# Causal masking of the score maxima moved from TensorE to VectorE, with SBUF reclaimed by aliasing start-up buffers and a shorter ring of kept rows

A Trainium2 kernel in raw Bass, reviewed for correctness before it was run.

## The reference

~~~python
import numpy as np
import jax
import jax.numpy as jnp
def _softmax(x, axis=-1):
    return jax.nn.softmax(x, axis=axis)
def _gelu(x):
    return jax.nn.gelu(x, approximate=True)
def _silu(x):
    return jax.nn.silu(x)
def _sigmoid(x):
    return jax.nn.sigmoid(x)
def _layernorm(x, axis=-1, eps=1e-05):
    m = jnp.mean(x, axis=axis, keepdims=True)
    v = jnp.var(x, axis=axis, keepdims=True)
    return (x - m) / jnp.sqrt(v + eps)
def _scatter_add(tgt, idx, src, axis=0):
    return tgt.at[idx].add(src)
def _segment_sum(src, seg, n):
    return jax.ops.segment_sum(src, seg, n)
kernel_name = 'mk_macaron_d1_jaxref_r8_e9f776'
def setup_inputs(seed: int=0):
    np.random.seed(seed)
    _w = jnp.asarray
    def _L0_attn_setup():
        import jax, jax.numpy as jnp
        import numpy as np
        DILATION_RATE = 4
        SEGMENT_SIZE = 64
        key = jax.random.key(seed)
        x = jax.random.normal(key, (4, 1024, 128), dtype=jnp.float32)
        return {'x': x}
    _L0_attn_in = _L0_attn_setup()
    def _L0_ffn_setup():
        import jax, jax.numpy as jnp
        import numpy as np
        B, S, D, H, E, K, F = (1, 128, 128, 16, 8, 2, 512)
        def layernorm(x, g, b, eps=1e-05):
            m = x.mean(-1, keepdims=True)
            v = ((x - m) ** 2).mean(-1, keepdims=True)
            return (x - m) * jax.lax.rsqrt(v + eps) * g + b
        key = jax.random.key(seed)
        ks = jax.random.split(key, 8)
        n = lambda k, shape, sc: jax.random.normal(k, shape, dtype=jnp.float32) * sc
        return {'x': n(ks[0], (B, S, D), 1.0), 'w_qkv': n(ks[1], (D, 3 * D), D ** (-0.5)), 'w_o': n(ks[2], (D, D), D ** (-0.5)), 'g1': jnp.ones((D,), jnp.float32), 'b1': jnp.zeros((D,), jnp.float32), 'wg': n(ks[3], (D, E), D ** (-0.5)), 'w1': n(ks[4], (E, D, F), D ** (-0.5)), 'bb1': jnp.zeros((E, F), jnp.float32), 'w2': n(ks[5], (E, F, D), F ** (-0.5)), 'bb2': jnp.zeros((E, D), jnp.float32), 'g2': jnp.ones((D,), jnp.float32), 'b2': jnp.zeros((D,), jnp.float32)}
    _L0_ffn_in = _L0_ffn_setup()
    _d = {'L0_attn_x': _L0_attn_in['x'], 'L0_ffn_w_qkv': _L0_ffn_in['w_qkv'], 'L0_ffn_w_o': _L0_ffn_in['w_o'], 'L0_ffn_g1': _L0_ffn_in['g1'], 'L0_ffn_b1': _L0_ffn_in['b1'], 'L0_ffn_wg': _L0_ffn_in['wg'], 'L0_ffn_w1': _L0_ffn_in['w1'], 'L0_ffn_bb1': _L0_ffn_in['bb1'], 'L0_ffn_w2': _L0_ffn_in['w2'], 'L0_ffn_bb2': _L0_ffn_in['bb2'], 'L0_ffn_g2': _L0_ffn_in['g2'], 'L0_ffn_b2': _L0_ffn_in['b2']}
    _x0 = _d['L0_attn_x']
    _d['L0_attn_x'] = jax.random.normal(jax.random.fold_in(jax.random.key(seed), 1), (16, 256, 128), dtype=_x0.dtype)
    del _x0
    return _d
def reference(L0_attn_x, L0_ffn_w_qkv, L0_ffn_w_o, L0_ffn_g1, L0_ffn_b1, L0_ffn_wg, L0_ffn_w1, L0_ffn_bb1, L0_ffn_w2, L0_ffn_bb2, L0_ffn_g2, L0_ffn_b2):
    def _L0_attn_ref(x):
        import jax, jax.numpy as jnp
        import numpy as np
        DILATION_RATE = 4
        SEGMENT_SIZE = 64
        r, seg = (DILATION_RATE, SEGMENT_SIZE)
        B, S, D = x.shape
        n = S // r
        g = n // seg
        scale = 1.0 / jnp.sqrt(jnp.asarray(D, dtype=x.dtype))
        xs = x.reshape(B, g, seg, r, D)
        scores = jnp.einsum('bgqrd,bgkrd->brgqk', xs, xs) * scale
        probs = jax.nn.softmax(scores, axis=-1)
        out = jnp.einsum('brgqk,bgkrd->bgqrd', probs, xs)
        return out.reshape(B, S, D) / r
    def _L0_ffn_ref(x, w_qkv, w_o, g1, b1, wg, w1, bb1, w2, bb2, g2, b2):
        import jax, jax.numpy as jnp
        import numpy as np
        B, S, D, H, E, K, F = (1, 128, 128, 16, 8, 2, 512)
        def layernorm(x, g, b, eps=1e-05):
            m = x.mean(-1, keepdims=True)
            v = ((x - m) ** 2).mean(-1, keepdims=True)
            return (x - m) * jax.lax.rsqrt(v + eps) * g + b
        b, s, d = x.shape
        hd = d // H
        qkv = x @ w_qkv
        q, k, v = jnp.split(qkv, 3, axis=-1)
        to_heads = lambda t: t.reshape(b, s, H, hd).transpose(0, 2, 1, 3)
        q, k, v = (to_heads(q), to_heads(k), to_heads(v))
        scores = jnp.einsum('bhqd,bhkd->bhqk', q, k) / jnp.sqrt(jnp.float32(hd))
        causal = jnp.tril(jnp.ones((s, s), bool))
        scores = jnp.where(causal, scores, jnp.finfo(scores.dtype).min)
        attn = jax.nn.softmax(scores, axis=-1)
        o = jnp.einsum('bhqk,bhkd->bhqd', attn, v)
        o = o.transpose(0, 2, 1, 3).reshape(b, s, d) @ w_o
        h = layernorm(x + o, g1, b1)
        probs = jax.nn.softmax(h @ wg, axis=-1)
        topv, topi = jax.lax.top_k(probs, K)
        topv = topv / topv.sum(-1, keepdims=True)
        w = (topv[..., None] * jax.nn.one_hot(topi, E, dtype=h.dtype)).sum(-2)
        h1 = jax.nn.gelu(jnp.einsum('bsd,edf->ebsf', h, w1) + bb1[:, None, None, :])
        y = jnp.einsum('ebsf,efd->ebsd', h1, w2) + bb2[:, None, None, :]
        moe = jnp.einsum('ebsd,bse->bsd', y, w)
        return layernorm(h + moe, g2, b2)
    x = L0_attn_x
    x = x + 0.5 * _L0_ffn_ref(_layernorm(x, axis=-1), L0_ffn_w_qkv, L0_ffn_w_o, L0_ffn_g1, L0_ffn_b1, L0_ffn_wg, L0_ffn_w1, L0_ffn_bb1, L0_ffn_w2, L0_ffn_bb2, L0_ffn_g2, L0_ffn_b2)
    x = x + _L0_attn_ref(_layernorm(x, axis=-1))
    x = x + 0.5 * _L0_ffn_ref(_layernorm(x, axis=-1), L0_ffn_w_qkv, L0_ffn_w_o, L0_ffn_g1, L0_ffn_b1, L0_ffn_wg, L0_ffn_w1, L0_ffn_bb1, L0_ffn_w2, L0_ffn_bb2, L0_ffn_g2, L0_ffn_b2)
    return x
_drawn_inputs = setup_inputs
def setup_inputs(seed=0):
    import zlib
    import numpy as np
    out = dict(_drawn_inputs(seed))
    spreads = {'L0_ffn_g1': (1.0, 0.2),
     'L0_ffn_b1': (0.0, 0.1),
     'L0_ffn_bb1': (0.0, 0.303),
     'L0_ffn_bb2': (0.0, 0.1),
     'L0_ffn_g2': (1.0, 0.2),
     'L0_ffn_b2': (0.0, 0.1)}
    factors = {}
    for name, (base, spread) in spreads.items():
        noise = np.random.default_rng([zlib.crc32(name.encode()), seed]).standard_normal(out[name].shape)
        drawn = base * np.exp(spread * noise) if base else spread * noise
        out[name] = jnp.asarray(drawn.astype(out[name].dtype))
    for name, factor in factors.items():
        out[name] = (out[name] * factor).astype(out[name].dtype)
    return out
~~~

## The kernel before

This version passed the check below.

Parts that the change does not touch are left out, as marked.

~~~python
from contextlib import ExitStack
import concourse.bass as bass
from concourse import mybir
ALU = mybir.AluOpType
ACT = mybir.ActivationFunctionType
AX = mybir.AxisListType
F32 = mybir.dt.float32
BF16 = mybir.dt.bfloat16
U32 = mybir.dt.uint32
I32 = mybir.dt.int32
P = 128
SEQS, S, D = 16, 256, 128
HEADS, HD = 16, 8
E, F = 8, 512
RATE = 4
CHUNKS = SEQS // 2
TOK = 2 * S
TT = TOK // P
FC = F // P
GROUPS = 4
EPS = 1e-5
MASKED = -1e30
SLOT = 32
JOBS = 2 * CHUNKS
SETS = JOBS // 2
SET_TT = 2 * TT
TILES = (2 * SET_TT * P + E * (P - 1)) // P
BATCH = 3
BATCHES = -(-TILES // BATCH)
HALVES = 4 * JOBS
RING = 4
PROBS = 3
WEIGHTS = 6
KEPT = 6
ACTS = 4
ROW = 2 * F + FC + D
def batch_tiles(q):
    return range(BATCH * q, min(BATCH * q + BATCH, TILES))
SLOTS = ("scores_0", "first_c", "turn_tiles", "second_a", "misc_1", "exps_0", "weigh_last", "second_b", "scores_1",
         "misc_2", "second_c", "exps_1", "weigh_0", "first_a", "misc_3", "first_b", "end")
FIRST_HALF, LAST_HALF = -9, HALVES + 26
def make_order():
    at = {(half, slot): [] for half in range(FIRST_HALF, LAST_HALF + 1) for slot in SLOTS}
    def put(half, slot, *pieces):
        at[half, slot].extend(pieces)
    for n in range(2 * JOBS):
        for h in range(2):
            half, j = 2 * n + h, 2 * h
            put(half - 2, "scores_0", ("scores", n, j))
            put(half - 2, "scores_1", ("scores", n, j + 1))
            put(half, "exps_0", ("exps", n, j))
            put(half, "exps_1", ("exps", n, j + 1))
# ... lines 53 to 74 left out
    for s in range(SETS):
# ... lines 76 to 92 left out
        for c in range(2):
# ... lines 94 to 102 left out
            else:
# ... lines 104 to 110 left out
                put(half + 1, "end", ("long_values", m, 1))
    return [p for half in range(FIRST_HALF, LAST_HALF + 1) for slot in SLOTS for p in at[half, slot]]
ORDER = make_order()
IN_RING = ("turn", "project", "values", "shift", "weigh", "rows", "merge", "attn_out", "turn_mid", "route", "rank",
           "turn_tiles", "first", "second", "long_turn", "long_scores", "long_values")
RING_NO = {p: n for n, p in enumerate(p for p in ORDER if p[0] in IN_RING)}
QUAD_NO = {p: n for n, p in enumerate(p for p in ORDER if p[0] in ("scores", "exps"))}
EXP_NO = {p: n for n, p in enumerate(p for p in ORDER if p[0] == "exps")}
def build(nc, x, w_qkv, w_o, g1, b1, wg, w1, bb1, w2, bb2, g2, b2, out):
    x_tiles = x.rearrange("(c q) (h p) d -> c p (q h) d", q=2, p=P)
    out_tiles = out.rearrange("(c q) (h p) d -> c p (q h) d", q=2, p=P)
    parts = nc.dram_tensor("query_key_parts", [2, 2, P, TOK], F32, kind="Internal").ap()
    packed = nc.dram_tensor("expert_weights", [E * P, ROW], F32, kind="Internal").ap()
    packed_of = packed.rearrange("(e p) n -> e p n", e=E)
    sorted_h = [nc.dram_tensor(f"sorted_rows{i}", [TILES * P, D], F32, kind="Internal").ap() for i in range(2)]
    sorted_y = [nc.dram_tensor(f"sorted_outputs{i}", [TILES * P, D], F32, kind="Internal").ap() for i in range(2)]
    with ExitStack() as ctx:
        def sb(name, shape, dt=F32):
            return ctx.enter_context(nc.sbuf_tensor(name, shape, dt))
        def sem(name):
            return ctx.enter_context(nc.semaphore(name))
        def sems(name, n):
            return [sem(f"{name}{i}") for i in range(n)]
        wqkv, wo, wgate = sb("wqkv", [P, 3 * D]), sb("wo", [P, D]), sb("wgate", [P, E])
        bb1_rows, bb1_t = sb("bb1_rows", [E * FC, P]), sb("bb1_t", [P, E * FC])
        g1_row, b1_row = sb("g1_row", [P, D]), sb("b1_row", [P, D])
        g2_row, b2_row = sb("g2_row", [P, D]), sb("b2_row", [P, D])
        g2_half, b2_half = sb("g2_half", [P, D]), sb("b2_half", [P, D])
        ident, ident_bf, causal = sb("ident", [P, P]), sb("ident_bf", [P, P], BF16), sb("causal", [P, P], BF16)
        before_bf, ones_bf = sb("before_bf", [P, P], BF16), sb("ones_bf", [P, P], BF16)
        row_of = sb("row_of", [P, SLOT])
        expert_no, steps_of = sb("expert_no", [P, E]), sb("steps_of", [P, E])
        tile_start, tiles_before = sb("tile_start", [P, TILES]), sb("tiles_before", [P, E, E])
        phase_of = sb("phase_of", [P, RATE])
        zeros = sb("zeros", [P, D])
        xs = sb("xs", [P, CHUNKS * TT, D])
        xn = sb("xn", [P, 4, TT, D])
        xn_t = sb("xn_t", [P, TOK])
        qk = sb("qk", [P, 2, TOK])
        q4, k4 = sb("q4", [P, 2, GROUPS, TOK]), sb("k4", [P, 2, GROUPS, TOK])
        q4s = sb("q4s", [P, 2, GROUPS, S])
        values = sb("values", [P, 2, TT, HEADS, SLOT])
        probs = sb("probs", [P, PROBS, 4, 3 * P])
        part_max = sb("part_max", [P, 3, 4, GROUPS])
        shift_cols = sb("shift_cols", [P, 2, 4, SLOT])
        attn_t = sb("attn_t", [P, 2, GROUPS, S])
        denom = sb("denom", [P, 2, HEADS])
        attn, attn_feat = sb("attn", [P, TT, D]), sb("attn_feat", [P, TOK])
        stats, moments = sb("stats", [P, 4, TT, 6]), sb("moments", [P, 4, TT, 2])
        var_eps, rstd, power = sb("var_eps", [P, 4, TT]), sb("rstd", [P, 4, TT]), sb("power", [P, TT])
        h_rows = sb("h_rows", [P, KEPT, TT, D])
        h_t = attn_feat
        logits = sb("logits", [P, TT, E])
        top8, top8_at = sb("top8", [P, TT, 8]), sb("top8_at", [P, TT, 8], U32)
        top_at = sb("top_at", [P, 2, TT])
        gap, gap_exp, gate_den = sb("gap", [P, TT]), sb("gap_exp", [P, TT]), sb("gate_den", [P, TT])
        gates = sb("gates", [P, 8, 2, TT])
        chosen = sb("chosen", [P, 2, 2, SET_TT, E])
        chosen_bf = sb("chosen_bf", [P, 2, SET_TT + 1, E], BF16)
        steps, tiles_e = sb("steps", [P, E, E]), sb("tiles_e", [P, E])
        bases, base_e = sb("bases", [P, E, E]), sb("base_e", [P, E])
        places, place_of = sb("places", [P, SET_TT, E]), sb("place_of", [P, 2, SET_TT, E])
        place_f, place = sb("place_f", [P, 2, SET_TT]), sb("place", [P, 2, 2 * SET_TT], U32)
        passed, expert_f = sb("passed", [1, TILES, E - 1]), sb("expert_f", [1, TILES])
        expert_at = sb("expert_at", [1, 2, TILES], I32)
        tile_rows = sb("tile_rows", [P, 2, BATCH, D])
        tile_t = sb("tile_t", [P, 2, BATCH, P])
        weights = sb("weights", [P, WEIGHTS, ROW])
        act = sb("act", [P, ACTS, FC, P])
        tile_y = sb("tile_y", [P, 2, BATCH, D])
        picked = sb("picked", [P, 2, 2, TT, D])
        end_rows = sb("end_rows", [P, 2, TT, D])
        long_xn = sb("long_xn", [P, TT, 132])
        long_xn_t = sb("long_xn_t", [P, TOK])
        long_e = sb("long_e", [P, 2, 2, S])
        long_rec = sb("long_rec", [P, TT])
        ps_quad = ctx.enter_context(nc.psum_tensor("ps_quad", [P, 4, 512], F32))
        ps_ring = ctx.enter_context(nc.psum_tensor("ps_ring", [P, RING, 512], F32))
        small_in, x_in = sem("small_in"), sems("x_in", CHUNKS)
        const_dve, const_pool = sem("const_dve"), sem("const_pool")
        bias_turned, bias_ready, packed_in = sem("bias_turned"), sem("bias_ready"), sem("packed_in")
        zeroed = sem("zeroed")
        ring_full, ring_free = sem("ring_full"), sems("ring_free", RING)
        pair_full, pair_free = sems("pair_full", 2), sems("pair_free", 2)
# ... lines 195 to 220 left out
        def pair_used(eng, piece, a):
            eng.wait_ge(pair_full[a], QUAD_NO[piece] + 1)
        def pair_emptied(eng, piece, a):
            eng.wait_ge(pair_free[a], QUAD_NO[piece] + 1)
        NORM, MID, END, LONG = range(4)
        def chunk_rows(m):
            return xs[:, TT * (m % CHUNKS):TT * (m % CHUNKS) + TT, :]
        def tile_no(s, t):
            return TILES * s + t
        def batch_no(s, q):
            return BATCHES * s + q
        def tile_of(k):
            return k // TILES, k % TILES
        SMALL = 8
        PACKED = 3 + E
        CONSTANTS_POOL = 4
        CONSTANTS_DVE = 3
        block = ctx.enter_context(nc.Block())
        @block.sync
        def _(sp):
            sp.dma_start(xs[:, 0:TT, :], x_tiles[0]).then_inc(x_in[0], 16)
            sp.dma_start(wqkv[:, :], w_qkv).then_inc(small_in, 16)
            sp.dma_start(wo[:, :], w_o).then_inc(small_in, 16)
            sp.dma_start(wgate[:, :], wg).then_inc(small_in, 16)
            sp.dma_start(bb1_rows[:, :], bb1.rearrange("e (c p) -> (e c) p", p=P)).then_inc(small_in, 16)
            for row, given in ((g1_row, g1), (b1_row, b1), (g2_row, g2), (b2_row, b2)):
                sp.dma_start(row[:, :], given.rearrange("(a n) -> a n", a=1).broadcast_to([P, D])
                             ).then_inc(small_in, 16)
            for c in range(1, CHUNKS):
                sp.dma_start(xs[:, TT * c:TT * (c + 1), :], x_tiles[c]).then_inc(x_in[c], 16)
            def pack():
                sp.dma_start(packed_of[:, :, 0:F], w1).then_inc(packed_in, 16)
                for e in range(E):
                    sp.dma_start(packed_of[e, :, F:2 * F].rearrange("p (c n) -> p c n", c=FC),
                                 w2[e].rearrange("(c p) n -> p c n", p=P)).then_inc(packed_in, 16)
                sp.dma_start(packed_of[:, :, 2 * F + FC:ROW], bb2.unsqueeze(1).broadcast_to([E, P, D])
                             ).then_inc(packed_in, 16)
                sp.wait_ge(bias_ready, 1)
                sp.dma_start(packed_of[:, :, 2 * F:2 * F + FC].rearrange("e p c -> p e c"),
                             bb1_t[:, :].rearrange("p (e c) -> p e c", e=E)).then_inc(packed_in, 16)
                sp.wait_ge(const_pool, CONSTANTS_POOL)
                for i in range(2):
                    sp.dma_start(sorted_h[i].rearrange("(t p) d -> p t d", p=P),
                                 zeros[:, :].unsqueeze(1).broadcast_to([P, TILES, D])).then_inc(zeroed, 16)
            def spread(m, which):
                rows = parts[m % 2, which]
                into = (q4, k4)[which]
                freed(sp, ("project", m, which))
                sp.dma_start(rows, qk[:, which, :]).then_inc(parts_out[which], 16)
                if m >= 2:
                    if which:
                        pair_used(sp, ("exps", 2 * m - 3, GROUPS - 1), 1)
                    else:
                        freed(sp, ("shift", 2 * m - 3))
                elif m == 0 and which:
                    sp.wait_ge(const_dve, CONSTANTS_DVE)
                    sp.wait_ge(const_pool, CONSTANTS_POOL)
                sp.wait_ge(parts_out[which], 16 * (m + 1))
                of_head = rows.rearrange("(j i d) t -> i d j t", j=GROUPS, i=4)
                for i in range(4):
                    sp.dma_start(into[32 * i + 4:32 * i + 4 + HD, m % 2, :, :], of_head[i]
# ... lines 282 to 285 left out
                n = batch_no(s, q)
                if n >= 2:
                    freed(sp, ("turn_tiles", (n - 2) // BATCHES, (n - 2) % BATCHES))
                k = len(batch_tiles(q))
                sp.dma_start(tile_rows[:, n % 2, 0:k, :],
                             sorted_h[s % 2][BATCH * q * P:(BATCH * q + k) * P, :].rearrange("(t p) d -> p t d", p=P)
                             ).then_inc(tiles_in[n % 2], 16)
            def load_weights(s, t):
                if t == 0:
                    sp.wait_ge(places_ready, s + 1)
                if (s, t) == (0, 0):
                    sp.wait_ge(packed_in, 16 * PACKED)
                k = tile_no(s, t)
                if k >= WEIGHTS:
                    freed(sp, ("second",) + tile_of(k - WEIGHTS))
                row = sp.value_load(expert_at[0:1, s % 2, t:t + 1], min_val=0, max_val=(E - 1) * P)
                sp.dma_start(weights[:, k % WEIGHTS, :], packed[bass.ds(row, P), :]
                             ).then_inc(weights_in[k % WEIGHTS], 16)
            def store_tiles(s, q):
                n = batch_no(s, q)
                sp.wait_ge(tile_y_ready, n + 1)
                k = len(batch_tiles(q))
                sp.dma_start(sorted_y[s % 2][BATCH * q * P:(BATCH * q + k) * P, :].rearrange("(t p) d -> p t d", p=P),
                             tile_y[:, n % 2, 0:k, :]).then_inc(tile_y_out[n % 2], 16)
            def store(c):
                sp.wait_ge(result_ready, CHUNKS + c + 1)
                sp.dma_start(out_tiles[c], chunk_rows(c)).then_inc(stored, 16)
            pieces = {"spread": spread, "load_tiles": load_tiles, "load_weights": load_weights,
                      "store_tiles": store_tiles, "store": store}
            for kind, *at in ORDER:
                if kind in pieces:
                    pieces[kind](*at)
                if (kind, *at) == ("spread", 1, 0):
                    pack()
            sp.wait_ge(stored, 16 * CHUNKS)
        @block.tensor
        def _(pe):
# ... lines 323 to 328 left out
            def project(m, which):
                use = ("project", m, which)
                freed(pe, ("turn", m))
                take(pe, use)
                pe.matmul(bank(use), wqkv[:, which * D:(which + 1) * D], xn_t[:, :], start=True, stop=True
                          ).then_inc(ring_full, 1)
            def project_values(m):
                use = ("values", m)
                take(pe, use)
                for tt in range(TT):
                    mm = pe.matmul(bank(use)[:, tt * P:(tt + 1) * P], xn_t[:, tt * P:(tt + 1) * P],
                                   wqkv[:, 2 * D:3 * D], start=True, stop=True)
                mm.then_inc(ring_full, 1)
            def scores(n, j):
                m, at, par = n // 2, n % 2 * S, n // 2 % 2
                if j == 0 and n % 2 == 0:
                    for which in range(2):
                        pe.wait_ge(parts_in[which][par], 64 * (m // 2 + 1))
                no = QUAD_NO["scores", n, j]
                for a in range(2):
                    if no:
                        pe.wait_ge(pair_free[a], no)
                    for i in (2 * a, 2 * a + 1):
                        rows = slice(32 * i, 32 * i + SLOT)
                        pe.matmul(ps_quad[:, i, 0:S], q4[rows, par, j, at + P:at + S], k4[rows, par, j, at:at + S],
                                  start=True, stop=True, tile_position=(32 * i, 0))
                    for i in (2 * a, 2 * a + 1):
                        rows = slice(32 * i, 32 * i + SLOT)
                        pe.matmul(ps_quad[:, i, S:3 * P], q4[rows, par, j, at:at + P], k4[rows, par, j, at:at + P],
                                  start=False, stop=True, tile_position=(32 * i, 0), skip_group_check=True)
                for a in range(2):
                    for i in (2 * a, 2 * a + 1):
                        mm = pe.matmul(ps_quad[:, i, P:3 * P], ident_bf[:, :],
                                       causal[:, :].unsqueeze(1).broadcast_to([P, 2, P]), start=False, stop=True,
                                       skip_group_check=True)
                    mm.then_inc(pair_full[a], 1)
            def shift(n):
                use = ("shift", n)
                pe.wait_ge(shift_ready, n + 1)
                take(pe, use)
                for qt in range(2):
                    mm = pe.transpose(bank(use)[:, qt * P:(qt + 1) * P],
                                      shift_cols[:, qt, :, :].rearrange("p i r -> p (i r)"), ident[:, :])
                mm.then_inc(ring_full, 1)
            def exps(n, j):
                at, par = n % 2 * S, n // 2 % 2
                if j == 0:
                    freed(pe, ("shift", n))
                for a in range(2):
                    pe.wait_ge(pair_free[a], QUAD_NO["exps", n, j])
                    for i in (2 * a, 2 * a + 1):
                        rows = slice(32 * i, 32 * i + SLOT)
                        pe.matmul(ps_quad[:, i, 0:P], k4[rows, par, j, at + P:at + S], q4s[rows, n % 2, j, P:S],
                                  start=True, stop=True, tile_position=(32 * i, 0))
                    for i in (2 * a, 2 * a + 1):
                        rows = slice(32 * i, 32 * i + SLOT)
                        mm = pe.matmul(ps_quad[:, i, P:3 * P], k4[rows, par, j, at:at + P], q4s[rows, n % 2, j, :],
                                       start=True, stop=True, tile_position=(32 * i, 0))
                    mm.then_inc(pair_full[a], 1)
            def weigh(n, j):
                use, par, b = ("weigh", n, j), n // 2 % 2, n % 2
                r = EXP_NO["exps", n, j] % PROBS
                if j == 0 and b == 0:
# ... lines 392 to 481 left out
            def long_turn(c):
# ... lines 483 to 485 left out
                for tt in range(TT):
                    mm = pe.transpose(bank(use)[:, tt * P:(tt + 1) * P], long_xn[:, tt, 0:D], ident[:, :])
                mm.then_inc(ring_full, 1)
            def long_scores(c, b):
# ... lines 490 to 492 left out
                for kt in range(2):
                    mm = pe.matmul(bank(use)[:, kt * S:(kt + 1) * S],
                                   long_xn_t[:, b * S + kt * P:b * S + (kt + 1) * P],
                                   long_xn_t[:, b * S:(b + 1) * S], start=True, stop=True)
                mm.then_inc(ring_full, 1)
            def long_values(c, b):
                use = ("long_values", c, b)
                pe.wait_ge(long_masked, 2 * c + b + 1)
                take(pe, use)
                for qt in range(2):
                    for kt in range(2):
                        mm = pe.matmul(bank(use)[:, qt * S:qt * S + D + 1],
                                       long_e[:, b, kt, qt * P:(qt + 1) * P], long_xn[:, 2 * b + kt, 0:D + 1],
                                       start=(kt == 0), stop=(kt == 1))
                mm.then_inc(ring_full, 1)
            pe.wait_ge(small_in, 16 * SMALL)
            pe.wait_ge(const_pool, CONSTANTS_POOL)
            pe.wait_ge(const_dve, CONSTANTS_DVE)
            pe.transpose(ps_quad[:, 0, 0:E * FC], bb1_rows[:, :], ident[0:E * FC, 0:E * FC]).then_inc(bias_turned, 1)
            pe.wait_ge(bias_ready, 1)
            pieces = {"turn": turn, "project": project, "values": project_values, "scores": scores, "shift": shift,
                      "exps": exps, "weigh": weigh, "rows": rows, "merge": merge, "attn_out": attn_out,
                      "turn_mid": turn_mid, "route": route, "rank": rank, "turn_tiles": turn_tiles, "first": first,
                      "second": second, "long_turn": long_turn, "long_scores": long_scores,
                      "long_values": long_values}
            for kind, *at in ORDER:
                if kind in pieces:
                    pieces[kind](*at)
        @block.scalar
        def _(sc):
            def turn(m):
                if m:
                    full(sc, ("values", m - 1))
                full(sc, ("turn", m))
                sc.activation(xn_t[:, :], bank(("turn", m)), ACT.Copy).then_inc(free_sem(("turn", m)), 1)
            def project(m, which):
                if which:
                    if m:
                        sc.wait_ge(parts_out[which], 16 * m)
                    full(sc, ("project", m, which))
                    sc.activation(qk[:, which, :], bank(("project", m, which)), ACT.Copy
                                  ).then_inc(free_sem(("project", m, which)), 1)
            def exps(n, j):
                r = EXP_NO["exps", n, j]
                if r >= PROBS:
                    before = r - PROBS
                    full(sc, ("weigh", before // GROUPS, before % GROUPS))
                for a in range(2):
                    pair_used(sc, ("exps", n, j), a)
                    sc.activation(probs[:, r % PROBS, 2 * a:2 * a + 2, :], ps_quad[:, 2 * a:2 * a + 2, 0:3 * P], ACT.Exp,
                                  scale=HD ** -0.5).then_inc(pair_free[a], 1)
            def weigh(n, j):
                use = ("weigh", n, j)
                if n >= 2 and j == 0:
                    full(sc, ("rows", n - 2, 1))
                full(sc, use)
                sc.activation(attn_t[:, n % 2, j, :], bank(use)[:, 0:S], ACT.Copy).then_inc(free_sem(use), 1)
            def merge(m):
                if m:
                    full(sc, ("route", m - 1))
                full(sc, ("merge", m))
                sc.activation(attn_feat[:, :], bank(("merge", m)), ACT.Copy).then_inc(free_sem(("merge", m)), 1)
            def gate(m):
                sc.wait_ge(gap_ready, m + 1)
                sc.activation(gap_exp[:, :], gap[:, :], ACT.Exp).then_inc(gap_exp_ready, 1)
            def turn_tiles(s, q):
# ... lines 559 to 563 left out
                k = len(batch_tiles(q))
                sc.activation(tile_t[:, n % 2, 0:k, :].rearrange("p t k -> p (t k)"), bank(use)[:, 0:k * P], ACT.Copy
                              ).then_inc(free_sem(use), 1)
            def first(s, t):
# ... lines 568 to 570 left out
                full(sc, use)
                for f in range(FC):
                    ins = sc.activation(act[:, k % ACTS, f, :], bank(use)[:, f * P:(f + 1) * P], ACT.Gelu_apprx_tanh,
                                        bias=weights[:, k % WEIGHTS, 2 * F + f:2 * F + f + 1])
                ins.then_inc(free_sem(use), 1)
            def long_turn(c):
                if c:
                    full(sc, ("long_scores", c - 1, 1))
                full(sc, ("long_turn", c))
                sc.activation(long_xn_t[:, :], bank(("long_turn", c)), ACT.Copy).then_inc(free_sem(("long_turn", c)), 1)
            def long_scores(c, b):
                use = ("long_scores", c, b)
                if c:
                    full(sc, ("long_values", c - 1, b))
                full(sc, use)
                sc.activation(long_e[:, b, :, :].rearrange("p k q -> p (k q)"), bank(use), ACT.Exp, scale=D ** -0.5
                              ).then_inc(free_sem(use), 1)
            sc.wait_ge(small_in, 16 * SMALL)
            sc.activation(g2_half[:, :], g2_row[:, :], ACT.Copy, scale=0.5)
            sc.activation(b2_half[:, :], b2_row[:, :], ACT.Copy, scale=0.5)
            sc.wait_ge(bias_turned, 1)
            sc.activation(bb1_t[:, :], ps_quad[:, 0, 0:E * FC], ACT.Copy).then_inc(bias_ready, 1)
            pieces = {"turn": turn, "project": project, "exps": exps, "weigh": weigh, "merge": merge, "gate": gate,
                      "turn_tiles": turn_tiles, "first": first, "long_turn": long_turn, "long_scores": long_scores}
            for kind, *at in ORDER:
                if kind in pieces:
                    pieces[kind](*at)
        @block.vector
        def _(dve):
            count = [0]
            def step(ins):
                count[0] += 1
                ins.then_inc(dve_done, 1)
            def settle():
                dve.wait_ge(dve_done, count[0])
            def statistics(which, rows_of):
                for tt in range(TT):
                    ins = dve.bn_stats(stats[:, which, tt, :], rows_of(tt))
                step(ins)
                settle()
                for tt in range(TT):
                    ins = dve.bn_aggr(moments[:, which, tt, :], stats[:, which, tt, :])
                step(ins)
                settle()
                dve.tensor_scalar(var_eps[:, which, :], moments[:, which, :, 1], EPS, None, ALU.add
                                  ).then_inc(var_ready[which], 1)
            def normalise(which, n, to, rows_of):
# ... lines 618 to 640 left out
                                    ).then_inc(free_sem(("project", m, which)), 1)
            def project_values(m):
                use = ("values", m)
                if m >= 2:
                    full(dve, ("weigh", 2 * m - 3, GROUPS - 1))
                full(dve, use)
                dve.tensor_copy(values[:, m % 2, :, :, 0:HD],
                                bank(use).rearrange("p (t h d) -> p t h d", t=TT, h=HEADS)).then_inc(free_sem(use), 1)
            def scores(n, j):
                for a in range(2):
                    heads = slice(2 * a, 2 * a + 2)
                    pair_used(dve, ("scores", n, j), a)
                    dve.tensor_reduce(part_max[:, :, heads, j].rearrange("p c i -> p i c"),
                                      ps_quad[:, heads, 0:3 * P].rearrange("p i (c k) -> p i c k", c=3), AX.X, ALU.max
                                      ).then_inc(pair_free[a], 1)
                if j == GROUPS - 1:
                    if n:
                        full(dve, ("shift", n - 1))
                    for a in range(2):
                        pair_emptied(dve, ("scores", n, j), a)
                    dve.tensor_tensor(shift_cols[:, 1, :, 0:GROUPS], part_max[:, 0, :, :], part_max[:, 1, :, :],
                                      ALU.max)
                    dve.tensor_copy(shift_cols[:, 0, :, 0:GROUPS], part_max[:, 2, :, :]).then_inc(shift_ready, 1)
            def shift(n):
                use = ("shift", n)
                if n >= 2:
                    pair_used(dve, ("exps", n - 2, GROUPS - 1), 1)
                full(dve, use)
                dve.tensor_tensor(q4s[:, n % 2, :, :], q4[:, n // 2 % 2, :, n % 2 * S:n % 2 * S + S],
                                  bank(use)[:, 0:S].unsqueeze(1).broadcast_to([P, GROUPS, S]), ALU.add
                                  ).then_inc(free_sem(use), 1)
            def rows(n, qt):
# ... lines 673 to 675 left out
                full(dve, use)
                heads = bank(use).rearrange("p (h c) -> p h c", h=HEADS)
                step(dve.reciprocal(denom[:, qt, :], heads[:, :, HD]))
                settle()
                dve.tensor_tensor(attn[:, tt, :].rearrange("p (h d) -> p h d", h=HEADS), heads[:, :, 0:HD],
                                  denom[:, qt, :].unsqueeze(2).broadcast_to([P, HEADS, HD]), ALU.mult
                                  ).then_inc(free_sem(use), 1)
            def attn_out(m):
                use = ("attn_out", m)
                full(dve, use)
                dve.tensor_tensor(xn[:, m % 4, :, :], bank(use).rearrange("p (t d) -> p t d", t=TT),
                                  xn[:, m % 4, :, :], ALU.add).then_inc(free_sem(use), 1)
            def mid_norm(m):
                freed(dve, ("attn_out", m))
# ... lines 690 to 715 left out
            def gate(m):
# ... lines 717 to 726 left out
                dve.tensor_tensor(chosen_bf[:, s % 2, first:first + TT, :], chosen[:, s % 2, 0, first:first + TT, :],
                                  chosen[:, s % 2, 1, first:first + TT, :], ALU.add).then_inc(chosen_ready, 1)
                dve.wait_ge(gap_exp_ready, m + 1)
                step(dve.tensor_scalar(gate_den[:, :], gap_exp[:, :], 1.0, None, ALU.add))
# ... lines 731 to 766 left out
            def second(s, t):
# ... lines 768 to 771 left out
                dve.tensor_tensor(tile_y[:, n % 2, t % BATCH, :], bank(use)[:, 0:D],
                                  weights[:, k % WEIGHTS, 2 * F + FC:ROW], ALU.add).then_inc(free_sem(use), 1)
                if t == batch_tiles(t // BATCH)[-1]:
                    freed(dve, use)
# ... lines 776 to 850 left out
        def _(pool):
# ... lines 852 to 870 left out
            def residual(m):
                pool.wait_ge(xn_ready, m + 1)
                pool.tensor_tensor(chunk_rows(m), chunk_rows(m), b2_half[:, :].unsqueeze(1).broadcast_to([P, TT, D]),
                                   ALU.add).then_inc(residual_ready, 1)
            def mid_norm_apply(m):
                if m >= KEPT:
                    pool.wait_ge(combined, m - KEPT + 1)
                pool.wait_ge(mid_ready, m + 1)
                pool.tensor_tensor(xn[:, m % 4, :, :], xn[:, m % 4, :, :],
                                   g1_row[:, :].unsqueeze(1).broadcast_to([P, TT, D]), ALU.mult).then_inc(h_scaled, 1)
                pool.wait_ge(h_scaled, m + 1)
                pool.tensor_tensor(h_rows[:, m % KEPT, :, :], xn[:, m % 4, :, :],
                                   b1_row[:, :].unsqueeze(1).broadcast_to([P, TT, D]), ALU.add).then_inc(h_ready, 1)
            def scatter(s, t):
                if t == 0:
                    pool.wait_ge(places_ready, s + 1)
                if s == 0 and t == 0:
                    pool.wait_ge(zeroed, 32)
                if s >= 2 and t == 0:
                    for par in range(2):
                        pool.wait_ge(tile_y_out[par], 16 * (BATCHES // 2) * (s - 1))
                m = 2 * s + t // TT
                for n in range(2):
                    pool.indirect_dma_start(
                        sorted_h[s % 2][:, :],
                        bass.IndirectOffsetOnAxis(place[:, s % 2, n * SET_TT + t:n * SET_TT + t + 1], 0),
                        h_rows[:, m % KEPT, t % TT, :], None).then_inc(scattered[s % 2], 16)
            def gather(m, tt):
                s, t = m // 2, m % 2 * TT + tt
                if tt == 0:
                    for par in range(2):
                        pool.wait_ge(tile_y_out[par], 16 * (BATCHES // 2) * (s + 1))
                    if m >= 2:
                        pool.wait_ge(combined, m - 1)
# ... lines 905 to 909 left out
            def end_norm_apply(m):
                pool.wait_ge(end_normed, m + 1)
                pool.tensor_tensor(end_rows[:, m % 2, :, :], end_rows[:, m % 2, :, :],
                                   g2_half[:, :].unsqueeze(1).broadcast_to([P, TT, D]), ALU.mult
                                   ).then_inc(end_scaled, 1)
            def long_scores(c, b):
                freed(pool, ("long_scores", c, b))
                pairs = long_e[:, b, :, :].rearrange("p k (n r) -> p (k n) r", r=RATE)
                pool.tensor_tensor(pairs, pairs,
                                   phase_of[:, :].unsqueeze(1).broadcast_to([P, 2 * S // RATE, RATE]), ALU.mult
                                   ).then_inc(long_masked, 1)
            pool.memset(ident[:, :], 0.0)
            pool.memset(causal[:, :], 0.0)
            pool.memset(before_bf[:, :], 1.0)
            pool.memset(ones_bf[:, :], 1.0)
            pool.memset(zeros[:, :], 0.0)
            pool.memset(power[:, :], -0.5)
            pool.memset(tiles_before[:, :, :], 0.0).then_inc(const_pool, 1)
            pool.wait_ge(const_pool, 1)
            pool.affine_select(out=ident[:, :], in_=ident[:, :], compare_op=ALU.not_equal, fill=1.0, base=0,
                               pattern=[[-1, P]], channel_multiplier=1).then_inc(const_pool, 1)
            pool.affine_select(out=causal[:, :], in_=causal[:, :], compare_op=ALU.is_ge, fill=MASKED, base=0,
                               pattern=[[-1, P]], channel_multiplier=1)
            pool.affine_select(out=before_bf[:, :], in_=before_bf[:, :], compare_op=ALU.is_ge, fill=0.0, base=-1,
                               pattern=[[1, P]], channel_multiplier=-1).then_inc(const_pool, 1)
            for e in range(E):
                pool.memset(expert_no[:, e:e + 1], float(e))
                pool.memset(steps_of[:, e:e + 1], float(P * e))
                if e:
                    pool.memset(tiles_before[:, e, 0:e], float(P))
            for t in range(TILES):
                ins = pool.memset(tile_start[:, t:t + 1], float(P * t))
            ins.then_inc(const_pool, 1)
            pool.wait_ge(bias_ready, 1)
            pieces = {"exps": exps, "residual": residual, "norm": norm, "mid_norm": mid_norm,
                      "mid_norm_apply": mid_norm_apply, "scatter": scatter, "gather": gather, "end_norm": end_norm, "end_norm_apply": end_norm_apply, "long_norm": long_norm,
                      "long_scores": long_scores}
            for kind, *at in ORDER:
                if kind in pieces:
                    pieces[kind](*at)
_INS = ['L0_attn_x', 'L0_ffn_w_qkv', 'L0_ffn_w_o', 'L0_ffn_g1', 'L0_ffn_b1', 'L0_ffn_wg', 'L0_ffn_w1',
        'L0_ffn_bb1', 'L0_ffn_w2', 'L0_ffn_bb2', 'L0_ffn_g2', 'L0_ffn_b2']
def kernel(**inputs):
# ... lines 953 to 958 left out
    for name in _INS:
        a = _np.ascontiguousarray(inputs[name])
        arrays[f"in_{name}"] = a
        args.append(nc.dram_tensor(f"in_{name}", a.shape, _mybir.dt.from_np(a.dtype), kind="ExternalInput").ap())
    out = nc.dram_tensor("out_rows", [SEQS, S, D], _mybir.dt.float32, kind="ExternalOutput").ap()
# ... lines 964 to 967 left out
~~~

## The change

The score pass needs the causal mask only for its row maxima, so the identity-times-mask matmuls leave TensorE. VectorE instead adds `causal` to the two diagonal blocks while moving them from PSUM into a new `masked` buffer, frees the bank pair, and reduces from SBUF afterwards. The 4 KiB per partition for `masked` comes from placing `bb1_rows` and `zeros` inside `weights` slots not yet in use, scaling `g2` and `b2` in place, and cutting `KEPT` from 6 to 5.

~~~diff
--- before.py
+++ after.py
@@ -30,9 +30,9 @@
 HALVES = 4 * JOBS
 RING = 4
 PROBS = 3
 WEIGHTS = 6
-KEPT = 6
+KEPT = 5
 ACTS = 4
 ROW = 2 * F + FC + D
 def batch_tiles(q):
     return range(BATCH * q, min(BATCH * q + BATCH, TILES))
@@ -131,28 +131,26 @@
             return ctx.enter_context(nc.semaphore(name))
         def sems(name, n):
             return [sem(f"{name}{i}") for i in range(n)]
         wqkv, wo, wgate = sb("wqkv", [P, 3 * D]), sb("wo", [P, D]), sb("wgate", [P, E])
-        bb1_rows, bb1_t = sb("bb1_rows", [E * FC, P]), sb("bb1_t", [P, E * FC])
+        bb1_t = sb("bb1_t", [P, E * FC])
         g1_row, b1_row = sb("g1_row", [P, D]), sb("b1_row", [P, D])
-        g2_row, b2_row = sb("g2_row", [P, D]), sb("b2_row", [P, D])
         g2_half, b2_half = sb("g2_half", [P, D]), sb("b2_half", [P, D])
         ident, ident_bf, causal = sb("ident", [P, P]), sb("ident_bf", [P, P], BF16), sb("causal", [P, P], BF16)
         before_bf, ones_bf = sb("before_bf", [P, P], BF16), sb("ones_bf", [P, P], BF16)
         row_of = sb("row_of", [P, SLOT])
         expert_no, steps_of = sb("expert_no", [P, E]), sb("steps_of", [P, E])
         tile_start, tiles_before = sb("tile_start", [P, TILES]), sb("tiles_before", [P, E, E])
         phase_of = sb("phase_of", [P, RATE])
-        zeros = sb("zeros", [P, D])
         xs = sb("xs", [P, CHUNKS * TT, D])
         xn = sb("xn", [P, 4, TT, D])
         xn_t = sb("xn_t", [P, TOK])
         qk = sb("qk", [P, 2, TOK])
         q4, k4 = sb("q4", [P, 2, GROUPS, TOK]), sb("k4", [P, 2, GROUPS, TOK])
         q4s = sb("q4s", [P, 2, GROUPS, S])
         values = sb("values", [P, 2, TT, HEADS, SLOT])
         probs = sb("probs", [P, PROBS, 4, 3 * P])
-        part_max = sb("part_max", [P, 3, 4, GROUPS])
+        part_max, masked = sb("part_max", [P, 3, 4, GROUPS]), sb("masked", [P, 2, 2, 2, P])
         shift_cols = sb("shift_cols", [P, 2, 4, SLOT])
         attn_t = sb("attn_t", [P, 2, GROUPS, S])
         denom = sb("denom", [P, 2, HEADS])
         attn, attn_feat = sb("attn", [P, TT, D]), sb("attn_feat", [P, TOK])
@@ -175,8 +173,9 @@
         expert_at = sb("expert_at", [1, 2, TILES], I32)
         tile_rows = sb("tile_rows", [P, 2, BATCH, D])
         tile_t = sb("tile_t", [P, 2, BATCH, P])
         weights = sb("weights", [P, WEIGHTS, ROW])
+        bb1_rows, zeros = weights[0:E * FC, 0, 0:P], weights[:, 1, 0:D]
         act = sb("act", [P, ACTS, FC, P])
         tile_y = sb("tile_y", [P, 2, BATCH, D])
         picked = sb("picked", [P, 2, 2, TT, D])
         end_rows = sb("end_rows", [P, 2, TT, D])
@@ -241,10 +240,10 @@
             sp.dma_start(xs[:, 0:TT, :], x_tiles[0]).then_inc(x_in[0], 16)
             sp.dma_start(wqkv[:, :], w_qkv).then_inc(small_in, 16)
             sp.dma_start(wo[:, :], w_o).then_inc(small_in, 16)
             sp.dma_start(wgate[:, :], wg).then_inc(small_in, 16)
-            sp.dma_start(bb1_rows[:, :], bb1.rearrange("e (c p) -> (e c) p", p=P)).then_inc(small_in, 16)
-            for row, given in ((g1_row, g1), (b1_row, b1), (g2_row, g2), (b2_row, b2)):
+            sp.dma_start(bb1_rows, bb1.rearrange("e (c p) -> (e c) p", p=P)).then_inc(small_in, 16)
+            for row, given in ((g1_row, g1), (b1_row, b1), (g2_half, g2), (b2_half, b2)):
                 sp.dma_start(row[:, :], given.rearrange("(a n) -> a n", a=1).broadcast_to([P, D])
                              ).then_inc(small_in, 16)
             for c in range(1, CHUNKS):
                 sp.dma_start(xs[:, TT * c:TT * (c + 1), :], x_tiles[c]).then_inc(x_in[c], 16)
@@ -260,9 +259,9 @@
                              bb1_t[:, :].rearrange("p (e c) -> p e c", e=E)).then_inc(packed_in, 16)
                 sp.wait_ge(const_pool, CONSTANTS_POOL)
                 for i in range(2):
                     sp.dma_start(sorted_h[i].rearrange("(t p) d -> p t d", p=P),
-                                 zeros[:, :].unsqueeze(1).broadcast_to([P, TILES, D])).then_inc(zeroed, 16)
+                                 zeros.unsqueeze(1).broadcast_to([P, TILES, D])).then_inc(zeroed, 16)
             def spread(m, which):
                 rows = parts[m % 2, which]
                 into = (q4, k4)[which]
                 freed(sp, ("project", m, which))
@@ -294,8 +293,9 @@
                 if t == 0:
                     sp.wait_ge(places_ready, s + 1)
                 if (s, t) == (0, 0):
                     sp.wait_ge(packed_in, 16 * PACKED)
+                    sp.wait_ge(zeroed, 32)
                 k = tile_no(s, t)
                 if k >= WEIGHTS:
                     freed(sp, ("second",) + tile_of(k - WEIGHTS))
                 row = sp.value_load(expert_at[0:1, s % 2, t:t + 1], min_val=0, max_val=(E - 1) * P)
@@ -353,15 +353,11 @@
                         pe.matmul(ps_quad[:, i, 0:S], q4[rows, par, j, at + P:at + S], k4[rows, par, j, at:at + S],
                                   start=True, stop=True, tile_position=(32 * i, 0))
                     for i in (2 * a, 2 * a + 1):
                         rows = slice(32 * i, 32 * i + SLOT)
-                        pe.matmul(ps_quad[:, i, S:3 * P], q4[rows, par, j, at:at + P], k4[rows, par, j, at:at + P],
-                                  start=False, stop=True, tile_position=(32 * i, 0), skip_group_check=True)
-                for a in range(2):
-                    for i in (2 * a, 2 * a + 1):
-                        mm = pe.matmul(ps_quad[:, i, P:3 * P], ident_bf[:, :],
-                                       causal[:, :].unsqueeze(1).broadcast_to([P, 2, P]), start=False, stop=True,
-                                       skip_group_check=True)
+                        mm = pe.matmul(ps_quad[:, i, S:3 * P], q4[rows, par, j, at:at + P],
+                                       k4[rows, par, j, at:at + P], start=False, stop=True,
+                                       tile_position=(32 * i, 0), skip_group_check=True)
                     mm.then_inc(pair_full[a], 1)
             def shift(n):
                 use = ("shift", n)
                 pe.wait_ge(shift_ready, n + 1)
@@ -507,9 +503,9 @@
                 mm.then_inc(ring_full, 1)
             pe.wait_ge(small_in, 16 * SMALL)
             pe.wait_ge(const_pool, CONSTANTS_POOL)
             pe.wait_ge(const_dve, CONSTANTS_DVE)
-            pe.transpose(ps_quad[:, 0, 0:E * FC], bb1_rows[:, :], ident[0:E * FC, 0:E * FC]).then_inc(bias_turned, 1)
+            pe.transpose(ps_quad[:, 0, 0:E * FC], bb1_rows, ident[0:E * FC, 0:E * FC]).then_inc(bias_turned, 1)
             pe.wait_ge(bias_ready, 1)
             pieces = {"turn": turn, "project": project, "values": project_values, "scores": scores, "shift": shift,
                       "exps": exps, "weigh": weigh, "rows": rows, "merge": merge, "attn_out": attn_out,
                       "turn_mid": turn_mid, "route": route, "rank": rank, "turn_tiles": turn_tiles, "first": first,
@@ -585,10 +581,10 @@
                 full(sc, use)
                 sc.activation(long_e[:, b, :, :].rearrange("p k q -> p (k q)"), bank(use), ACT.Exp, scale=D ** -0.5
                               ).then_inc(free_sem(use), 1)
             sc.wait_ge(small_in, 16 * SMALL)
-            sc.activation(g2_half[:, :], g2_row[:, :], ACT.Copy, scale=0.5)
-            sc.activation(b2_half[:, :], b2_row[:, :], ACT.Copy, scale=0.5)
+            sc.activation(g2_half[:, :], g2_half[:, :], ACT.Copy, scale=0.5)
+            sc.activation(b2_half[:, :], b2_half[:, :], ACT.Copy, scale=0.5)
             sc.wait_ge(bias_turned, 1)
             sc.activation(bb1_t[:, :], ps_quad[:, 0, 0:E * FC], ACT.Copy).then_inc(bias_ready, 1)
             pieces = {"turn": turn, "project": project, "exps": exps, "weigh": weigh, "merge": merge, "gate": gate,
                       "turn_tiles": turn_tiles, "first": first, "long_turn": long_turn, "long_scores": long_scores}
@@ -649,16 +645,22 @@
             def scores(n, j):
                 for a in range(2):
                     heads = slice(2 * a, 2 * a + 2)
                     pair_used(dve, ("scores", n, j), a)
-                    dve.tensor_reduce(part_max[:, :, heads, j].rearrange("p c i -> p i c"),
-                                      ps_quad[:, heads, 0:3 * P].rearrange("p i (c k) -> p i c k", c=3), AX.X, ALU.max
+                    dve.tensor_tensor(masked[:, a, :, :, :],
+                                      ps_quad[:, heads, P:3 * P].rearrange("p i (c k) -> p i c k", c=2),
+                                      causal[:, :].unsqueeze(1).unsqueeze(1).broadcast_to([P, 2, 2, P]), ALU.add)
+                    dve.tensor_reduce(part_max[:, 0, heads, j], ps_quad[:, heads, 0:P], AX.X, ALU.max
                                       ).then_inc(pair_free[a], 1)
+                for a in range(2):
+                    heads = slice(2 * a, 2 * a + 2)
+                    pair_emptied(dve, ("scores", n, j), a)
+                    step(dve.tensor_reduce(part_max[:, 1:3, heads, j].rearrange("p c i -> p i c"),
+                                           masked[:, a, :, :, :], AX.X, ALU.max))
                 if j == GROUPS - 1:
                     if n:
                         full(dve, ("shift", n - 1))
-                    for a in range(2):
-                        pair_emptied(dve, ("scores", n, j), a)
+                    settle()
                     dve.tensor_tensor(shift_cols[:, 1, :, 0:GROUPS], part_max[:, 0, :, :], part_max[:, 1, :, :],
                                       ALU.max)
                     dve.tensor_copy(shift_cols[:, 0, :, 0:GROUPS], part_max[:, 2, :, :]).then_inc(shift_ready, 1)
             def shift(n):
@@ -921,9 +923,9 @@
             pool.memset(ident[:, :], 0.0)
             pool.memset(causal[:, :], 0.0)
             pool.memset(before_bf[:, :], 1.0)
             pool.memset(ones_bf[:, :], 1.0)
-            pool.memset(zeros[:, :], 0.0)
+            pool.memset(zeros, 0.0)
             pool.memset(power[:, :], -0.5)
             pool.memset(tiles_before[:, :, :], 0.0).then_inc(const_pool, 1)
             pool.wait_ge(const_pool, 1)
             pool.affine_select(out=ident[:, :], in_=ident[:, :], compare_op=ALU.not_equal, fill=1.0, base=0,
~~~

## The check

The check is the build for the chip, then a run in the instruction-level simulator with its race detector on. The run must end, and the outputs must be finite and agree with the reference within bounds. The ways it can end:

A. it passes
B. a data race: two accesses to the same memory (SBUF, PSUM or DRAM) that nothing orders, a PSUM bank conflict among them
C. a semaphore race: a wait that different increments can meet, or an increment or clear that is not ordered with a wait and can change what the wait sees
D. deadlock or hang: instructions wait on each other for ever, whether the build finds the cycle, the simulator stops, or the run times out
E. NaN or inf turns up in an output or on the way
F. wrong values: finite, but they differ from the reference by more than the check allows
G. a read of memory that was never written or still holds another tile's data, or an access out of bounds
H. the build refuses the kernel: no space, an operand or instruction that the hardware rules do not allow, or a check of the builder such as low-precision accumulation
I. the chip stops the program with an error

## The review, before the run

**Ring of kept rows (`KEPT` 6 to 5).** Pool writes `h_rows[m % 5]` in `mid_norm_apply(m)` after `pool.wait_ge(combined, m - KEPT + 1)`, so combine(m-5) is done. The earlier scatter DMA's read is covered through the tile pipeline: `gather` waits on `tile_y_out` before combine can run.

The remaining danger is deadlock. If Pool's order puts `mid_norm_apply(m+5)` before the gathers that combine(m) needs, Pool waits for itself. Those lines of `make_order` are not shown, so this has to be bounded.
- Chunk m takes halves 4m to 4m+3, so `mid_norm_apply(m+5)` falls at about 4m+25 or later.
- Chunk m+8 is the second FFN pass over the same rows. Its first scores sit at half 4m+30, and its norm, turn, projection and spread come before that.
- combine(m), the end norm and the whole long attention of chunk m must precede that norm.
- That puts combine(m) near 4m+25 at the latest, and probably a few halves earlier.

Five slots therefore appear sufficient, with thin margin. This place deserves the least trust.

**`bb1_rows` in `weights` slot 0.** Its DMA is covered by PE's `small_in` wait. The transpose leads to `bias_turned`, then `bias_ready`, which SP waits for inside `pack()`. `load_weights(0,0)` then waits for `packed_in` at 16*11; 1+8+1+1 = 11 DMAs. Ordered.

**`zeros` in slot 1.** The Pool memset precedes the `const_pool` increments, and SP waits for 4 of them before the two DMAs. The new `sp.wait_ge(zeroed, 32)` stands in `load_weights(0,0)`, ahead of k=1, which is the first write to slot 1. Two DMAs of 16 make 32. `pack()` has already been issued by then, as the older `packed_in` wait required.

**`g2_half`, `b2_half`.** Eight small loads match `SMALL = 8`. ScalarE waits for all 128 before scaling in place. Pool still waits for `bias_ready`, incremented by a later ScalarE instruction.

**Scores on PE.** The first matmul (`start=True`) clears the bits of its bank. The second writes columns 256:384 with `start=False`, so it overwrites. Row tile i alone writes bank i. One `pair_full[a]` increment per piece remains, now on the last matmul of each pair.

**Scores on VectorE.**
- `causal` is written by Pool, and PE waits for `const_pool` before any scores. `pair_full` carries that order to VectorE.
- `pair_free[a]` is incremented by the reduce that follows the add. VectorE is FIFO, so PE cannot refill a bank during either read.
- `pair_emptied` waits for QUAD_NO+1, which orders the `masked` write before its reduce. Later increments of `pair_free` need a PE refill gated on that same value, so no other increment can satisfy the wait early.
- Every second reduce goes through `step`. `settle()` at j = 3 orders `part_max[:, 1:3]` before `shift_cols`, and plane 0 is covered by `pair_emptied`.
- `masked[a]` is rewritten in the next piece after the reduce read it. This is write-after-read on one in-order engine.

**Shapes and rules.** The add has [P,2,2,128] operands: three free dims, one PSUM input and fp32 output. `c=0` is columns 128:256 and goes to plane 1; `c=1` is 256:384 and goes to plane 2, as before. Query on partitions and key on the free axis matches `causal`.

**Numerics.** The mask is still -1e30 added in fp32, used only for maxima. The exp path is unchanged.

**Space.** Removed: 512 (`bb1_rows`) + 1024 (`g2_row`, `b2_row`) + 512 (`zeros`) + 2048 (one `h_rows` slot) = 4096 bytes. `masked` takes 1024 × 4 = 4096 bytes. The total does not grow.

**Smaller doubts.** Hidden lines could reuse the name `masked`, read `zeros` later, or assume an even ring. The visible users take `m % KEPT` one chunk at a time.

Chances: A 0.79, B 0.05, C 0.01, D 0.07, E 0.01, F 0.02, G 0.01, H 0.04, I 0.00.

Forecast: A

## The result

The version failed with a data race.

~~~text
RaceCondition: Single-core race (core 0)
WRITE(masked) without proper synchronization with prior op READ(masked) which is DVE instruction #36, but this WRITE is only synchronized with DVE instructions through #35.
Prior Instruction I-14091 : DVE TensorReduce wait:S[pair_free0]>=1 out=[dt.float32@part_max_set+16:[[48, 128], [4, 2], [16, 2]]] in=[dt.float32@masked_set:[[1024, 128], [128, 4], [1, 128]]] op=AluOpType.max axis=AxisListType.X  update:S[dve_done]++1
Current Instruction I-14095 : DVE TensorTensor wait:S[pair_full0]>=2 out=[dt.float32@masked_set:[[1024, 128], [1, 512]]] in=[dt.float32@ps_quad_set+128:[[2048, 128], [512, 2], [1, 256]], dt.bfloat16@causal_set:[[128, 128], [0, 2], [0, 2], [1, 128]]] op=AluOpType.add 
~~~

## The repair

A later version passed the same check. Against the failing version:

~~~diff
--- before.py
+++ after.py
@@ -587,19 +587,19 @@
             sc.wait_ge(bias_turned, 1)
             sc.activation(bb1_t[:, :], ps_quad[:, 0, 0:E * FC], ACT.Copy).then_inc(bias_ready, 1)
             pieces = {"turn": turn, "project": project, "exps": exps, "weigh": weigh, "merge": merge, "gate": gate,
                       "turn_tiles": turn_tiles, "first": first, "long_turn": long_turn, "long_scores": long_scores}
             for kind, *at in ORDER:
                 if kind in pieces:
                     pieces[kind](*at)
         @block.vector
         def _(dve):
-            count = [0]
+            count, maxima_done = [0], [0, 0]
             def step(ins):
                 count[0] += 1
                 ins.then_inc(dve_done, 1)
             def settle():
                 dve.wait_ge(dve_done, count[0])
             def statistics(which, rows_of):
                 for tt in range(TT):
                     ins = dve.bn_stats(stats[:, which, tt, :], rows_of(tt))
                 step(ins)
@@ -640,28 +640,31 @@
                 if m >= 2:
                     full(dve, ("weigh", 2 * m - 3, GROUPS - 1))
                 full(dve, use)
                 dve.tensor_copy(values[:, m % 2, :, :, 0:HD],
                                 bank(use).rearrange("p (t h d) -> p t h d", t=TT, h=HEADS)).then_inc(free_sem(use), 1)
             def scores(n, j):
                 for a in range(2):
                     heads = slice(2 * a, 2 * a + 2)
                     pair_used(dve, ("scores", n, j), a)
+                    if maxima_done[a]:
+                        dve.wait_ge(dve_done, maxima_done[a])
                     dve.tensor_tensor(masked[:, a, :, :, :],
                                       ps_quad[:, heads, P:3 * P].rearrange("p i (c k) -> p i c k", c=2),
                                       causal[:, :].unsqueeze(1).unsqueeze(1).broadcast_to([P, 2, 2, P]), ALU.add)
                     dve.tensor_reduce(part_max[:, 0, heads, j], ps_quad[:, heads, 0:P], AX.X, ALU.max
                                       ).then_inc(pair_free[a], 1)
                 for a in range(2):
                     heads = slice(2 * a, 2 * a + 2)
                     pair_emptied(dve, ("scores", n, j), a)
                     step(dve.tensor_reduce(part_max[:, 1:3, heads, j].rearrange("p c i -> p i c"),
                                            masked[:, a, :, :, :], AX.X, ALU.max))
+                    maxima_done[a] = count[0]
                 if j == GROUPS - 1:
                     if n:
                         full(dve, ("shift", n - 1))
                     settle()
                     dve.tensor_tensor(shift_cols[:, 1, :, 0:GROUPS], part_max[:, 0, :, :], part_max[:, 1, :, :],
                                       ALU.max)
                     dve.tensor_copy(shift_cols[:, 0, :, 0:GROUPS], part_max[:, 2, :, :]).then_inc(shift_ready, 1)
             def shift(n):
                 use = ("shift", n)
~~~

## Which parts matter

Each of these was run through the same check:

- only the part of the repair at lines 596 to 596 (from `count = [0]`) of the failing version: failed with a data race, as before
- the repair without its part at lines 649 to 649 (from `dve.tensor_tensor(masked[:, a, :, :, :],`) of the failing version: failed with a data race, as before
- the repair without its part at lines 659 to 659 (from `if j == GROUPS - 1:`) of the failing version: failed with a data race, as before

## Why

**The fault.** `masked` has one buffer per pair `a`, used again on every score piece. It is written by the add `dve.tensor_tensor(masked[:, a, :, :, :],` and read later in the same piece by the second reduce, `step(dve.tensor_reduce(part_max[:, 1:3, heads, j]...`. Except after j = 3, nothing in `scores` makes the next piece's add wait until that reduce has finished.

The next add has one guard, `pair_used(dve, ("scores", n, j), a)`, a wait on `pair_full[a]`. PE raises that after refilling the bank pair, and the refill waits on `pair_free[a]`. But `pair_free[a]` is raised by the first reduce, the one on `ps_quad[:, heads, 0:P]`, which comes before the read of `masked`. The pair handshake therefore protects the PSUM banks and says nothing about `masked`. The second reduce raises only `dve_done`, and the only wait on that count in `scores` is `settle()` under `if j == GROUPS - 1:`.

**The trip in the message.**
- The prior instruction writes `part_max_set+16` with head step 4. Plane 1 starts at 4 × 4 = 16, so this is j = 0 and heads 0 and 1, that is a = 0.
- It waits `S[pair_free0]>=1`, which is `QUAD_NO + 1` for the first quad piece, `("scores", 0, 0)`.
- The current instruction writes `masked_set` at offset 0 and waits `S[pair_full0]>=2`, so its `QUAD_NO` is 1. That is `("scores", 0, 1)`, because `make_order` puts the scores of n = 0 two halves before its exps.

Within the first piece VectorE issues add 0, PSUM reduce 0, add 1, PSUM reduce 1, masked reduce 0, masked reduce 1. If masked reduce 0 is #36, PSUM reduce 1 is #35. VectorE's own `pair_emptied` for a = 1 waits on the increment of that reduce. This fits "only synchronized with DVE instructions through #35": the last completion VectorE has observed is one instruction short of the read. The numbering is inferred from code order; the message does not say which instruction #35 is.

The same gap follows from the code for a = 1 and for the steps j = 1 to 2 and 2 to 3, unless a wait in another piece, such as a `settle()`, closes it in between. From j = 3 to the next j = 0 the existing `settle()` already closes it. The tool reported only the first case.

**The repair.** `maxima_done[a] = count[0]`, set straight after the `step`, records the `dve_done` value that the masked reduce of pair `a` brings. `dve.wait_ge(dve_done, maxima_done[a])` before the next add waits for exactly that value. On the first piece the entry is 0 and the wait is skipped; nothing has read `masked` yet.

This is a real order: the increment belongs to the reading instruction and fires on its completion. It does not merely quiet the checker.

The part runs decide that the wait and the recording are both needed. With only `maxima_done` declared, the race remains. Without the wait it remains. Without the recording it remains too, since the value stays 0 and the `if` never fires. The repair without the declaration alone was not run; the other two parts name that list.

**Not involved.** The repair leaves `KEPT = 5`, the aliasing of `bb1_rows` and `zeros` into `weights`, the in-place scaling of `g2_half` and `b2_half`, and the removal of the mask matmuls. The repaired version passes with all of them. A second copy of `masked` alternating by piece would move the reuse one piece further away; whether the `pair_emptied` waits of the piece between would then order it was not run.

## On a chip

This is not settled. The Trainium skill's VectorE page measures a stale read after write between consecutive unguarded VectorE instructions, and says one intervening VectorE instruction removes it; it gives no measurement for a write that follows a read. Here the code puts at least one other VectorE instruction between the read of `masked[:, a]` and the next write to it, so harm on silicon looks unlikely, but nothing shown proves it.

## The review in hindsight

The review reached the exact pair of accesses and dismissed it: "`masked[a]` is rewritten in the next piece after the reduce read it. This is write-after-read on one in-order engine." It assumed that program order on VectorE counts as order between a read and a later write. No line of code was cited for it.

The code gave reason to doubt that assumption. VectorE waits on its own work in several places nearby: `step` then `settle()` in `statistics`, and `pair_emptied` before the masked reduce. Those waits stand between a write and a later read, but they show that issue order alone was not relied on. The review itself credited `settle()` and `pair_emptied` with ordering VectorE against VectorE for `part_max` and for the `masked` write.

Applying the same question to the reuse would have shown it. After masked reduce 0 of piece j = 0, list the waits VectorE meets in `scores` before the add of j = 1: `pair_free[1]` and `pair_full[0]`. Both trace back to PSUM reduces issued before that read.

The place named for least trust, `KEPT`, was sound; the repaired version keeps it. The closing of the aliases, of the PSUM release and of the space arithmetic also holds.

## What to carry to other kernels

When a change adds a scratch buffer between two instructions of one engine, check the reuse as well as the first write-then-read: find a wait or an explicit drain, placed before the next write, that shows the last reader complete. Program order on the same engine did not satisfy this check's race detector. If the change also moves a release earlier, as `pair_free` here is raised before `masked` is read, the old handshake does not by itself cover the new buffer, so look for a wait that does.
